# A change to a kernel

A Trainium2 kernel in raw Bass. Each change is traced through the code before it is run; then its result is given, and at the end why.

## The inputs

From the reference program:

~~~python
kernel_name = 'mk_decoder_postln_d1_seqx_r8_bbb4d6'
~~~

The reference program's inputs, by name, type and shape:

~~~text
x: float32 [16, 128, 128]
ctx_1024: float32 [16, 128, 128]
L0_attn_ln_gamma: float32 [128]
L0_attn_ln_beta: float32 [128]
L0_attn_w_qkv: float32 [128, 3072]
L0_attn_w_out: float32 [1024, 128]
L0_attn_b_out: float32 [128]
L0_ffn_gate_w: float32 [128, 8]
L0_ffn_gate_b: float32 [8]
L0_ffn_w1: float32 [8, 128, 512]
L0_ffn_b1: float32 [8, 512]
L0_ffn_w2: float32 [8, 512, 128]
L0_ffn_b2: float32 [8, 128]
L0_ffn_ln_g: float32 [128]
L0_ffn_ln_b: float32 [128]
~~~

## The kernel

This version passes the check below. Parts that the changes do not touch are left out, as marked.

~~~python
# ... lines 1 to 3 stand in the diff
F32 = mybir.dt.float32
F32R = mybir.dt.float32r
U32 = mybir.dt.uint32
ALU = mybir.AluOpType
ACT = mybir.ActivationFunctionType
AX = mybir.AxisListType
B, N, D = 16, 128, 128
H, HD = 16, 64
PAIRS = H // 2
QUADS = H // 4
E, F = 8, 512
FT = F // 128
CHUNK = 512
BLOCK = 512
NBLOCKS = B * N // BLOCK
TPB = BLOCK // N
WCOLS = E * F // B
EPS = 1e-5
INV_TEMP = 1.0 / 0.9
# ... lines 23 to 28 left out
def made(count, most):
    return min(count, most) if isinstance(count, int) else count
class Count:
    def __init__(self, register, times=1, plus=0):
        self.register, self.times, self.plus = register, times, plus
    def __add__(self, n):
        return Count(self.register, self.times, self.plus + n)
    def __sub__(self, n):
        return self + -n
    def __mul__(self, n):
        return Count(self.register, self.times * n, self.plus * n)
    __radd__, __rmul__ = __add__, __mul__
def at(n):
    if isinstance(n, int):
        return n
    value = n.register * n.times if n.times != 1 else n.register
    return value + n.plus if n.plus else value
class Turn:
    def __init__(self, i, parity):
        self.i, self.parity, self.b = i, parity, 2 * i + parity
    def has(self, k):
        return not isinstance(self.b, int) or 0 <= self.b + k < B
    def ring(self, k):
        return (self.parity + k) % 2
def turns(eng, iteration):
    for b in range(-3, 4):
        iteration(Turn(b // 2, b % 2))
    with eng.Fori(0, B // 2 - 4) as i:
        iteration(Turn(Count(i, 1, 2), 0))
# ... lines 58 to 63 stand in the diff
def decoder_kernel(nc, x, ctx_kv, ln_gamma, ln_beta, w_qkv, w_out, b_out, gate_w, gate_b,
                   w1, b1, w2, b2, ffn_g, ffn_b, rope, masks, out):
    with ExitStack() as stack:
        def sb(name, shape, dt=F32):
            return stack.enter_context(nc.sbuf_tensor(name, shape, dt))
        def sem(name):
            return stack.enter_context(nc.semaphore(name))
        gates_dram = nc.dram_tensor("gates_by_expert", (E, B * N), F32, kind="Internal").ap()
        ps = stack.enter_context(nc.psum_tensor("ps", [128, 8, 512], F32))
        proj_ps = [ps[:, 0, :], ps[:, 1, :]]
        turn_ps = ps[:, 2, :]
        score_ps = [ps[:, 3, :], ps[:, 4, :]]
# ... lines 76 to 85 stand in the diff
        ropes = sb("ropes", [128, 2, 2, HD])
        vec_rows = sb("vec_rows", [2 + E * FT, 128])
        vec_cols = sb("vec_cols", [128, 2 + E * FT])
        gamma, beta = vec_cols[:, 0:1], vec_cols[:, 1:2]
        bout_bc = sb("bout_bc", [128, D])
        gateb_bc = sb("gateb_bc", [128, E])
        ffng_bc = sb("ffng_bc", [128, D])
        ffnb_bc = sb("ffnb_bc", [128, D])
# ... lines 94 to 99 stand in the diff
        wout = sb("wout", [128, PAIRS, D])
        w_stage = sb("w_stage", [128, 2, 2, WCOLS])
        w_hi = sb("w_hi", [128, 2, E * F], F32R)
        w_lo = sb("w_lo", [128, 2, E * F], F32R)
        x_all = sb("x_all", [128, B, D])
# ... lines 105 to 130 left out
        x2T = sb("x2T", [128, B * N])
        x2T_hi = sb("x2T_hi", [128, B * N], F32R)
        x2T_lo = sb("x2T_lo", [128, B * N], F32R)
        wqkv_in = [x2T[:, c * CHUNK:(c + 1) * CHUNK] for c in range(4)] + [
            v_sb[:, 1, j * CHUNK:(j + 1) * CHUNK] for j in range(2)]
        g_f = [rope_cos[:, n, :] for n in range(2)]
        g_hi = wqkv_hi[:, 0:4, :]
        g_lo = wqkv_lo[:, 0:4, :]
# ... lines 139 to 141 left out
        logits = sb("logits", [128, B, E])
        top = sb("top", [128, B, 8])
        top_at = sb("top_at", [128, B, 8], U32)
        top_atf = sb("top_atf", [128, B, 2])
        pair_g = sb("pair_g", [128, 4, B])
        hot = sb("hot", [128, 2, B, E])
        gates = sb("gates", [128, B, E])
        gatesT = headsT[0:E, :, :, :].rearrange("p r a b -> p (r a b)")
# ... lines 150 to 152 left out
        class Norm:
# ... lines 154 to 162 left out
            def moments(self, dve, tiles, n):
# ... lines 164 to 171 left out
                dve.tensor_scalar(self.veps[:, 0:k], self.mv[:, :, 1], EPS, None,
                                  ALU.add).then_inc(self.s_veps, 1)
            def root(self, pool, n):
                pool.wait_ge(self.s_veps, at(n))
                k = self.rstd.shape[1]
                pool.tensor_tensor(self.rstd[:, :], self.veps[:, :], half[:, :].to_broadcast([128, k]),
                                   ALU.pow).then_inc(self.s_rstd, 1)
# ... lines 179 to 191 left out
        s_scores = sem("scores_made")
# ... lines 193 to 204 left out
        s_negmax = sem("negmax_made")
# ... lines 206 to 219 left out
        s_exp = sem("exp_made")
# ... lines 221 to 224 left out
        s_x2T_sb = sem("x2T_copied")
# ... lines 226 to 231 left out
        s_x2_lo = sem("x2_lo_made")
        s_w_lo = sem("w_lo_made")
        s_logits = sem("logits_made")
        s_gsteps = sem("gating_steps_done")
        s_gexp = sem("gate_exp_made")
        s_gatesT = sem("gates_transposed")
        s_gatesT_sb = sem("gatesT_copied")
        s_gates_out = sem("gates_stored")
        s_gbc = [sem(f"gates_bc_loaded_{e}") for e in range(E)]
        s_h = sem("hidden_made")
        s_gelu = sem("gelu_made")
        s_g_lo = sem("gelu_lo_made")
        s_oe = sem("expert_out_made")
        s_b2 = sem("b2_part_made")
        s_weighted = sem("expert_weighted")
        s_acc = sem("experts_summed")
# ... lines 248 to 253 left out
        def bcast(v):
            return v.rearrange("(a n) -> a n", a=1).to_broadcast([128, v.shape[0]])
        def store(sp, k):
            sp.wait_ge(s_res, at(k + 1))
            sp.dma_start(out[bass.ds(at(TPB * k), TPB)].rearrange("b p d -> p b d"), res).then_inc(s_out, 16)
        @block.sync
        def _(sp):
            sp.sem_inc(s_out, 16)
            x_t = x.rearrange("b p d -> p b d")
            sp.dma_start(x_all[:, 0:2, :], x_t[:, 0:2, :]).then_inc(s_x[0], 16)
            for c, col in enumerate(CHUNKS):
                sp.dma_start(wqkv_in[c], w_qkv[:, col:col + CHUNK]).then_inc(s_wqkv[c], 16)
            sp.dma_start(x_all[:, 2:B, :], x_t[:, 2:B, :]).then_inc(s_x[1], 16)
            others = [(bout_bc[:, :], bcast(b_out)), (wout[:, :, :], w_out.rearrange("(t p) d -> p t d", p=128)),
                      (cmask[:, :], masks[1]), (iota8[:, :], masks[2][:, 0:E]), (gateb_bc[:, :], bcast(gate_b)),
                      (ffng_bc[:, :], bcast(ffn_g)), (ffnb_bc[:, :], bcast(ffn_b)), (gatew[:, :], gate_w),
                      (b2_rows[:, :], b2)]
            assert 16 * len(others) == CONSTS
            for dst, src in others:
                sp.dma_start(dst, src).then_inc(s_const, 16)
            def iteration(t):
                if t.has(0):
                    r, b = t.ring(0), t.b
                    after(sp, s_w_lo, b - 1)
                    sp.dma_start(w_stage[:, r, 0, :],
                                 w1[at(t.i), :, r * WCOLS:(r + 1) * WCOLS]).then_inc(s_w[r], 16)
                    sp.dma_start(w_stage[:, r, 1, :].rearrange("p (f d) -> p f d", d=D),
                                 w2[at(t.i), r * 2 * 128:(r + 1) * 2 * 128, :].rearrange("(f p) d -> p f d", p=128)
                                 ).then_inc(s_w[r], 16)
                if t.has(-1):
                    r = t.ring(-1)
# ... lines 285 to 292 stand in the diff
                    after(sp, s_weighted, E * (k - 1) + e + 1)
                    sp.dma_start(gates_bc[:, e, :],
# ... lines 295 to 300 stand in the diff
            store(sp, NBLOCKS - 1)
            sp.wait_ge(s_out, 16 * (NBLOCKS + 1))
        @block.scalar
        def _(act):
            for dst, src in [(ident[:, :], masks[0]), (vec_rows[0:1, :], ln_gamma.rearrange("(a n) -> a n", a=1)),
                             (vec_rows[1:2, :], ln_beta.rearrange("(a n) -> a n", a=1)),
                             (vec_rows[2:2 + E * FT, :], b1.rearrange("e (f p) -> (e f) p", p=128))]:
# ... lines 308 to 310 left out
                act.wait_ge(s_wqkv[c], 16)
                act.activation(wqkv_hi[:, c, :], wqkv_in[c], ACT.Copy).then_inc(s_wqkv_hi, 1)
# ... lines 313 to 318 stand in the diff
                for h in range(4):
                    e = act.activation(probs[:, t, h, :], score_ps[t % 2][:, h * N:(h + 1) * N], ACT.Exp,
                                       bias=negmax[:, t, h:h + 1], accum_out=den[:, t, h:h + 1])
                e.then_inc(s_exp, 1)
            def probsT_copy(b, t):
                act.wait_ge(s_probsT, at(4 * b + t + 1))
                after(act, s_pv, 2 * b + t // 2)
# ... lines 326 to 331 left out
            def iteration(t):
# ... lines 333 to 343 left out
                if t.has(2):
                    after(act, s_proj, 6 * (b + 1))
# ... lines 346 to 351 stand in the diff
                if t.has(-1):
                    probsT_copy(b - 1, 3)
# ... lines 354 to 359 stand in the diff
                    rotT_copy(b + 1, t.ring(1), 0)
                if t.has(0):
                    exps(b, 2)
                if t.has(-2):
                    act.wait_ge(s_cneg, at(b - 1))
                    act.activation(cprobs[:, :], cdots[:, :], ACT.Exp, bias=cneg[:, 1:2], scale=CROSS_SCALE,
                                   accum_out=cden[:, 0:1]).then_inc(s_cexp, 1)
                if t.has(-3):
                    act.wait_ge(s_x2T, at(b - 2))
# ... lines 369 to 374 stand in the diff
                    rotT_copy(b + 1, t.ring(1), 1)
                if t.has(0):
# ... lines 377 to 380 left out
                if t.has(1):
                    after(act, s_pv, 2 * b)
# ... lines 383 to 385 left out
                                       ACT.Copy).then_inc(s_v, 1)
                if t.has(0):
# ... lines 388 to 408 stand in the diff
            def wqkv_low(c):
# ... lines 410 to 415 stand in the diff
                o = rot[:, c % 2, :].rearrange("p (h s j) -> p h s j", s=2, j=HD // 2)
                co = rope_cos[:, c % 2, :].rearrange("p (h s j) -> p h s j", s=2, j=HD // 2)
                si = rope_sin[:, c % 2, :].rearrange("p (h s j) -> p h s j", s=2, j=HD // 2)
                pool.tensor_tensor(o[:, :, 0, :], co[:, :, 0, :], si[:, :, 1, :], ALU.add)
                pool.tensor_tensor(o[:, :, 1, :], co[:, :, 1, :], si[:, :, 0, :], ALU.add).then_inc(s_rot, 1)
            def normalise(b, t):
                pool.wait_ge(s_rden, at(4 * b + t + 1))
                pool.tensor_tensor(probs[:, t, :, :], probs[:, t, :, :],
                                   rden[:, t, :].unsqueeze(2).to_broadcast([128, 4, N]),
                                   ALU.mult).then_inc(s_probs, 1)
            def iteration(t):
# ... lines 427 to 437 left out
                if t.has(2):
                    pool.wait_ge(s_xn, at(2 * (b + 3)))
                    pool.tensor_tensor(xn_lo[:, t.ring(2), :], xn_f[:, t.ring(2), :], xn_hi[:, t.ring(2), :],
                                       ALU.subtract).then_inc(s_xn_lo, 1)
                if t.has(-3):
                    pool.wait_ge(s_x2, at(b - 2))
                    pool.tensor_copy(x_all[:, bass.ds(at(b - 3), 1), :], x2[:, t.ring(-3), :].unsqueeze(1)).then_inc(s_x2_kept, 1)
# ... lines 445 to 448 left out
                if isinstance(b, int) and b == -3:
                    wqkv_low(1)
                if isinstance(b, int) and b == -2:
# ... lines 452 to 459 left out
                if t.has(-3):
                    pool.wait_ge(s_x2T_sb, at(2 * (b - 2)))
                    pool.tensor_tensor(x2T_lo[:, bass.ds(at((b - 3) * N), N)], x2T[:, bass.ds(at((b - 3) * N), N)],
                                       x2T_hi[:, bass.ds(at((b - 3) * N), N)], ALU.subtract).then_inc(s_x2_lo, 1)
                if t.has(1):
                    rotate(b + 1, 3)
                if t.has(3):
                    if isinstance(b, int) and b == -3:
                        pool.wait_ge(s_const, CONSTS)
                    pool.wait_ge(s_xc, at(b + 4))
                    pool.tensor_tensor(x_all[:, bass.ds(at(b + 3), 1), :], x_all[:, bass.ds(at(b + 3), 1), :],
                                       bout_bc[:, :].unsqueeze(1), ALU.add).then_inc(s_biased, 1)
                if t.has(0):
# ... lines 473 to 479 stand in the diff
                pool.tensor_tensor(acc, acc, weighted[e % 2], ALU.add).then_inc(s_acc, 1)
            def finish(k):
                norm_f.root(pool, k + 1)
                pool.wait_ge(s_z, at(4 * k + 4))
                pool.tensor_tensor(z2, z1, ffng_bc[:, :].unsqueeze(1).to_broadcast([128, TPB, D]),
                                   ALU.mult).then_inc(s_affine, 1)
                pool.wait_ge(s_affine, at(3 * k + 1))
                pool.tensor_tensor(z2, z2, ffnb_bc[:, :].unsqueeze(1).to_broadcast([128, TPB, D]),
                                   ALU.add).then_inc(s_affine, 1)
                pool.wait_ge(s_affine, at(3 * k + 2))
                pool.tensor_tensor(z2, z2, x_all[:, bass.ds(at(TPB * k), TPB), :], ALU.add).then_inc(s_affine, 1)
                norm_3.root(pool, k + 1)
            def block_of(k, first):
                for e in range(1, E):
                    if e == 2 and not first:
                        finish(k - 1)
                    sum_expert(k, e)
            block_of(0, True)
            with pool.Fori(0, NBLOCKS - 1) as k:
                block_of(Count(k, 1, 1), False)
# ... lines 500 to 505 stand in the diff
                after(dve, s_rot, 4 * b + c - 1)
                p = proj_ps[c % 2].rearrange("p (h j) -> p h j", j=HD)
                for kind, dst in ((COS, rope_cos), (SIN, rope_sin)):
                    table = ropes[:, c % 2, kind, :].unsqueeze(1).to_broadcast([128, CHUNK // HD, HD])
                    ins = dve.tensor_tensor(dst[:, c % 2, :].rearrange("p (h j) -> p h j", j=HD), p, table, ALU.mult)
                ins.then_inc(s_roped, 1)
# ... lines 512 to 515 left out
            def recip(b, t):
                dve.wait_ge(s_exp, at(4 * b + t + 1))
                dve.reciprocal(rden[:, t, :], den[:, t, :]).then_inc(s_rden, 1)
            def heads_copy(b, r, o):
                dve.wait_ge(s_pv, at(2 * b + o + 1))
                dve.tensor_copy(headsT[:, r, 4 * o:4 * o + 4, :].rearrange("p a b -> p (a b)"),
                                pv_ps).then_inc(s_heads, 1)
# ... lines 523 to 528 stand in the diff
                                  ALU.subtract).then_inc(s_wqkv_lo[0], 1)
            def iteration(t):
# ... lines 531 to 535 left out
                if t.has(-3):
                    dve.wait_ge(s_cross, at(b - 2))
                    dve.wait_ge(s_crden, at(b - 2))
                    dve.scalar_tensor_tensor(y2[:, :], small_ps, cden[:, 1:2], x1[:, t.ring(-3), :], ALU.mult,
                                             ALU.add).then_inc(s_y2, 1)
                    dve.wait_ge(s_y2, at(b - 2))
                    norm_2.moments(dve, [y2[:, :]], b - 2)
                if t.has(1):
# ... lines 544 to 549 stand in the diff
                    normed(norm_2, b - 2, x2[:, t.ring(-3), :], y2[:, :]).then_inc(s_x2, 1)
                if t.has(1):
# ... lines 552 to 554 left out
                if t.has(-2):
                    dve.wait_ge(s_dots, at(b - 1))
                    dve.tensor_tensor(cdots[:, :], small_ps, cmask[:, :], ALU.add).then_inc(s_cdots, 1)
                    dve.wait_ge(s_cdots, at(b - 1))
# ... lines 559 to 564 stand in the diff
                    heads_copy(b - 1, t.ring(-1), 1)
                if t.has(1):
                    rope_products(b + 1, 2)
                if t.has(3):
                    if isinstance(b, int):
                        dve.wait_ge(s_x[0 if b + 3 < 2 else 1], 16)
                    norm_x.moments(dve, [x_all[:, bass.ds(at(b + 3), 1), :].rearrange("p a d -> p (a d)")], b + 4)
# ... lines 572 to 575 left out
                if t.has(-1):
                    dve.wait_ge(s_attn, at(b))
                    dve.wait_ge(s_biased, at(b))
                    dve.tensor_tensor(y1[:, :], small_ps, x_all[:, bass.ds(at(b - 1), 1), :].rearrange("p a d -> p (a d)"),
# ... lines 580 to 585 stand in the diff
                    after(dve, s_turned, b + 2)
                    normed(norm_x, b + 4, xc[:, t.ring(3), :],
                           x_all[:, bass.ds(at(b + 3), 1), :].rearrange("p a d -> p (a d)")).then_inc(s_xc, 1)
                if t.has(-1):
                    normed(norm_1, b, x1[:, t.ring(-1), :], y1[:, :]).then_inc(s_x1, 1)
                if t.has(-2):
                    dve.wait_ge(s_cexp, at(b - 1))
# ... lines 593 to 598 stand in the diff
                    wqkv_low(0)
                if isinstance(b, int) and b == -2:
                    wqkv_low(2)
                    wqkv_low(4)
# ... lines 603 to 644 stand in the diff
                after(dve, s_acc, E * k + e - 1)
                dve.tensor_tensor(weighted[e % 2], oe_ps[e % 2], gates_bc[:, e, :], ALU.mult).then_inc(s_weighted, 1)
                if e == 0:
                    dve.wait_ge(s_weighted, at(E * k + 1))
                    dve.wait_ge(s_b2, at(k + 1))
                    after(dve, s_fin, k)
                    dve.tensor_tensor(acc, weighted[0], b2_ps, ALU.add).then_inc(s_acc, 1)
            def finish_stats(k):
                dve.wait_ge(s_fin, at(k + 1))
                norm_f.moments(dve, [fin_ps[:, n * N:(n + 1) * N] for n in range(TPB)], k + 1)
            def finish_norm(k):
                dve.wait_ge(norm_f.s_rstd, at(k + 1))
                for n in range(TPB):
                    dve.tensor_scalar(z1[:, n, :], fin_ps[:, n * N:(n + 1) * N], norm_f.mv[:, n, 0:1],
                                      norm_f.rstd[:, n:n + 1], ALU.subtract, ALU.mult).then_inc(s_z, 1)
            def finish_stats2(k):
                dve.wait_ge(s_affine, at(3 * k + 3))
                norm_3.moments(dve, [z2[:, n, :] for n in range(TPB)], k + 1)
            def finish_norm2(k):
                dve.wait_ge(norm_3.s_rstd, at(k + 1))
                dve.wait_ge(s_out, at(16 * (k + 1)))
                for n in range(TPB):
# ... lines 667 to 696 stand in the diff
            finish_norm(k)
            finish_stats2(k)
            finish_norm2(k)
        @block.tensor
        def _(pe):
            pe.wait_ge(s_first, 16 * 4)
            pe.transpose(probsT_ps[:, 0:2 + E * FT], vec_rows[:, :], ident[0:2 + E * FT, 0:2 + E * FT]).then_inc(s_vecT, 1)
            def project(b, r, c):
                if c == 0:
                    pe.wait_ge(s_xn_lo, at(b + 1))
                if c < 2:
                    after(pe, s_v, 2 * b + c - 1)
                else:
                    pe.wait_ge(s_roped, at(4 * b + c - 1))
                if isinstance(b, int) and b == 0:
# ... lines 712 to 716 left out
            def turned_copied(b):
                after(pe, s_x1ctxT_sb, made(b - 1, B))
                after(pe, s_xn, made(2 * (b + 3), 2 * B))
            def transpose_rot(b, c):
                pe.wait_ge(s_rot, at(4 * b + c + 1))
                after(pe, s_rotT_sb, 4 * b + c)
                if c == 0 and isinstance(b, int):
                    turned_copied(b - 1)
                if c == 1:
                    after(pe, s_x2T_sb, 2 * (b - 3))
                if c == 2:
                    after(pe, s_cprobsT_sb, b - 2)
                if c == 3:
                    turned_copied(b)
                for p in range(4):
                    ins = pe.transpose(turn_ps[:, p * N:(p + 1) * N], rot[:, c % 2, p * 128:(p + 1) * 128], ident[:, :])
                ins.then_inc(s_rotT, 1)
            def turn_three(t):
# ... lines 735 to 739 left out
                if t.has(-2):
                    pe.wait_ge(s_x1, at(b - 1))
                    pe.wait_ge(s_ctx[t.ring(-2)], at(16 * t.i))
                    pe.transpose(turn_ps[:, 0:N], x1[:, t.ring(-2), :], ident[:, :])
                    ins = pe.transpose(turn_ps[:, N:2 * N], ctx_in[:, t.ring(-2), :], ident[:, :])
                if t.has(2):
                    pe.wait_ge(s_xc, at(b + 3))
                    ins = pe.transpose(turn_ps[:, 2 * N:3 * N], xc[:, t.ring(2), :], ident[:, :])
                ins.then_inc(s_turned, 1)
            def scores(b, r, t):
                pe.wait_ge(s_rotT_sb, at(4 * b + (2 if t < 2 else 4)))
                after(pe, s_exp, 4 * b + t - 1)
                for j in range(4):
                    pair, side = head_of(t, j)
                    rows = slice(HD * side, HD * side + HD)
                    ins = pe.matmul(score_ps[t % 2][:, j * N:(j + 1) * N], rotT[rows, r, 0, pair, :],
                                    rotT[rows, r, 1, pair, :], start=True, stop=True)
                ins.then_inc(s_scores, 1)
            def transpose_probs(b, t):
                pe.wait_ge(s_probs, at(4 * b + t + 1))
                after(pe, s_probsT_sb, 4 * b + t)
                for j in range(4):
                    ins = pe.transpose(probsT_ps[:, j * N:(j + 1) * N], probs[:, t, j, :], ident[:, :])
                ins.then_inc(s_probsT, 1)
            def values(b, r, o):
                pe.wait_ge(s_probsT_sb, at(4 * b + 2 * o + 2))
                pe.wait_ge(s_v, at(2 * b + 2))
                after(pe, s_heads, 2 * b + o)
                for j in range(8):
# ... lines 769 to 771 left out
                    ins = pe.matmul(pv_ps[HD * side:HD * side + HD, (j // 2) * N:(j // 2 + 1) * N],
# ... lines 773 to 784 stand in the diff
                if t.has(-3):
                    pe.wait_ge(s_cprobsT_sb, at(b - 2))
                    after(pe, s_y1, made(b - 1, B))
# ... lines 788 to 790 left out
                if t.has(1):
# ... lines 792 to 797 stand in the diff
                    transpose_probs(b - 1, 3)
                if t.has(0):
                    transpose_rot(b, 3)
                if t.has(-2):
                    pe.wait_ge(s_x1ctxT_sb, at(b - 1))
                    after(pe, s_y2, b - 2)
# ... lines 804 to 809 stand in the diff
                    values(b - 1, t.ring(-1), 1)
# ... lines 811 to 815 left out
                if t.has(-1):
                    pe.wait_ge(s_heads, at(2 * b))
                    after(pe, s_cdots, b - 1)
                    if isinstance(b, int) and b == 1:
                        pe.wait_ge(s_const, CONSTS)
                    for p in range(PAIRS):
                        ins = pe.matmul(small_ps, headsT[:, t.ring(-1), p, :], wout[:, p, :], start=(p == 0),
                                        stop=(p == PAIRS - 1))
                    ins.then_inc(s_attn, 1)
                if t.has(-3):
                    pe.wait_ge(s_x2, at(b - 2))
                    after(pe, s_rotT_sb, made(4 * (b + 1) + 1, 4 * B))
# ... lines 828 to 833 stand in the diff
                if t.has(1):
# ... lines 835 to 837 left out
                if t.has(-2):
                    pe.wait_ge(s_cexp, at(b - 1))
# ... lines 840 to 907 stand in the diff
def shape_constants():
    import numpy as np
# ... lines 910 to 919 left out
def kernel(**inputs):
    import numpy as _np
    import concourse.bacc as _bacc
    from concourse import mybir as _mybir
    from concourse.bass_utils import run_bass_kernel_spmd as _run
# ... lines 925 to 930 left out
    args.append(nc.dram_tensor("out_0_dram", (B, N, D), F32, kind="ExternalOutput").ap())
# ... lines 932 to 934 left out
~~~

## The check

Each version is built for the chip and then run in the instruction-level simulator with its race detector on. The run must end, and the outputs must be finite and agree with the reference within bounds. A version can fail by a data race, a semaphore race, a deadlock, NaN or inf, wrong values, a read of memory that it has not written, or a refusal by the build. The simulator fills memory that was never written with NaN and refuses most reads of bytes that still belong to an earlier tile.

## Change 1, to the kernel above

~~~diff
--- before.py
+++ after.py
@@ -1,3 +1,4 @@
+import math
 from contextlib import ExitStack
 import concourse.bass as bass
 from concourse import mybir
@@ -58,6 +59,8 @@
         iteration(Turn(Count(i, 1, 2), 1))
     for b in range(B - 4, B + 3):
         iteration(Turn(b // 2, b % 2))
+def drained(b, slot):
+    return (b, slot) if isinstance(b, int) and b >= B else None
 def after(eng, sem, count):
     if not isinstance(count, int) or count > 0:
         eng.wait_ge(sem, at(count))
@@ -76,10 +79,12 @@
         probsT_ps = ps[:, 5, :]
         pv_ps = ps[:, 6, :]
         small_ps = ps[:, 7, 0:N]
-        h_ps = [ps[:, n, :] for n in range(4)]
+        h_ps = [ps[:, n, :] for n in (0, 1, 3, 6)]
         oe_ps = [ps[:, 4, :], ps[:, 5, :]]
-        b2_ps = ps[:, 6, :]
+        b2_ps = ps[:, 2, :]
         fin_ps = ps[:, 7, :]
+        logits_ps = [oe_ps[0], fin_ps]
+        gatesT_ps = [oe_ps[0], oe_ps[1], h_ps[3], fin_ps]
         ident = sb("ident", [128, 128])
         cmask = sb("cmask", [128, 128])
         iota8 = sb("iota8", [128, E])
@@ -94,6 +99,7 @@
         gatew = sb("gatew", [128, E])
         b2_rows = sb("b2_rows", [E, D])
         half = sb("half", [128, 1])
+        euler = sb("euler", [128, 1])
         hold = sb("hold", [128, 1])
         wqkv_hi = sb("wqkv_hi", [128, 6, CHUNK], F32R)
         wqkv_lo = sb("wqkv_lo", [128, 6, CHUNK], F32R)
@@ -285,8 +291,8 @@
                     after(sp, s_cross, t.b - 2)
                     sp.dma_start(ctx_in[:, r, :], ctx_kv[at(t.b - 1)]).then_inc(s_ctx[r], 16)
             turns(sp, iteration)
-            sp.wait_ge(s_gatesT_sb, TPB)
-            sp.dma_start(gates_dram, gatesT[:, :]).then_inc(s_gates_out, 16)
+            sp.wait_ge(s_gatesT_sb, 1)
+            sp.dma_start(gates_dram[:, 0:BLOCK], gatesT[:, 0:BLOCK]).then_inc(s_gates_out, 16)
             sp.wait_ge(s_gates_out, 16)
             def gates_of(k):
                 for e in range(E):
@@ -295,6 +301,9 @@
                                  gates_dram[e:e + 1, bass.ds(at(BLOCK * k), BLOCK)].to_broadcast([128, BLOCK])
                                  ).then_inc(s_gbc[e], 16)
             gates_of(0)
+            sp.wait_ge(s_gatesT_sb, NBLOCKS)
+            sp.dma_start(gates_dram[:, BLOCK:B * N], gatesT[:, BLOCK:B * N]).then_inc(s_gates_out, 16)
+            sp.wait_ge(s_gates_out, 32)
             with sp.Fori(0, NBLOCKS - 1) as k:
                 gates_of(Count(k, 1, 1))
                 store(sp, Count(k))
@@ -313,6 +322,17 @@
             wqkv_high(0)
             wqkv_high(1)
             act.wait_ge(s_vec, 1)
+            def gelu(k, s):
+                act.wait_ge(s_h, at(E * FT * k + s + 1))
+                after(act, s_g_lo, E * FT * k + s - 1)
+                after(act, s_oe, E * FT * k + s - 3)
+                b1_col = vec_cols[:, 2 + s:3 + s]
+                act.activation(g_f[s % 2], h_ps[s % 4], ACT.Gelu, bias=b1_col).then_inc(s_gelu, 1)
+                act.activation(g_hi[:, s % 4, :], h_ps[s % 4], ACT.Gelu, bias=b1_col).then_inc(s_gelu, 1)
+            early = {(B + 1, 2): 0, (B + 1, 3): 1, (B + 2, 0): 2, (B + 2, 1): 3, (B + 2, 3): 4}
+            def drain(b, slot):
+                if drained(b, slot) in early:
+                    gelu(0, early[b, slot])
             def exps(b, t):
                 act.wait_ge(s_negmax, at(4 * b + t + 1))
                 after(act, s_probsT, 4 * (b - 1) + t + 1)
@@ -346,6 +366,7 @@
                     for xn in (xn_f, xn_hi):
                         act.activation(xn[:, t.ring(2), :], turn_ps[:, 2 * N:3 * N], ACT.Identity, bias=beta,
                                        scale=gamma).then_inc(s_xn, 1)
+                drain(b, 0)
                 if isinstance(b, int) and b == -2:
                     for c in range(2, 6):
                         wqkv_high(c)
@@ -354,6 +375,7 @@
                 if t.has(0):
                     rotT_copy(b, t.ring(0), 3)
                     exps(b, 1)
+                drain(b, 1)
                 if t.has(0):
                     probsT_copy(b, 0)
                 if t.has(1):
@@ -369,6 +391,7 @@
                     for x2_turned in (x2T, x2T_hi):
                         act.activation(x2_turned[:, bass.ds(at((b - 3) * N), N)], turn_ps[:, 0:N],
                                        ACT.Copy).then_inc(s_x2T_sb, 1)
+                drain(b, 2)
                 if t.has(0):
                     probsT_copy(b, 1)
                 if t.has(1):
@@ -388,21 +411,13 @@
                     act.wait_ge(s_w[t.ring(0)], at(32 * (t.i + 1)))
                     act.activation(w_hi[:, :, bass.ds(at(b * WCOLS), WCOLS)], w_stage[:, t.ring(0), :, :],
                                    ACT.Copy).then_inc(s_w_hi, 1)
+                drain(b, 3)
             turns(act, iteration)
-            act.wait_ge(s_gsteps, GATE_DIFF)
-            act.activation(pair_g[:, 1, :], pair_g[:, 0, :], ACT.Exp).then_inc(s_gexp, 1)
-            def block_of(k):
+            for s in range(len(early), E * FT):
+                gelu(0, s)
+            with act.Fori(0, NBLOCKS - 1) as k:
                 for s in range(E * FT):
-                    act.wait_ge(s_h, at(E * FT * k + s + 1))
-                    after(act, s_g_lo, E * FT * k + s - 1)
-                    after(act, s_oe, E * FT * k + s - 3)
-                    b1_col = vec_cols[:, 2 + s:3 + s]
-                    act.activation(g_f[s % 2], h_ps[s % 4], ACT.Gelu, bias=b1_col).then_inc(s_gelu, 1)
-                    act.activation(g_hi[:, s % 4, :], h_ps[s % 4], ACT.Gelu,
-                                   bias=b1_col).then_inc(s_gelu, 1)
-            block_of(0)
-            with act.Fori(0, NBLOCKS - 1) as k:
-                block_of(Count(k, 1, 1))
+                    gelu(Count(k, 1, 1), s)
         @block.gpsimd
         def _(pool):
             pool.wait_ge(s_half, 1)
@@ -410,6 +425,11 @@
                 pool.wait_ge(s_wqkv_hi, c + 1)
                 pool.tensor_tensor(wqkv_lo[:, c, :], wqkv_in[c], wqkv_hi[:, c, :],
                                    ALU.subtract).then_inc(s_wqkv_lo[1], 1)
+            def gate_exp(part):
+                pool.wait_ge(s_gsteps, GATE_STEPS * part + GATE_DIFF)
+                n0, n1 = ROUTED[part]
+                pool.tensor_tensor(pair_g[:, 1, n0:n1], euler[:, :].to_broadcast([128, n1 - n0]), pair_g[:, 0, n0:n1],
+                                   ALU.pow).then_inc(s_gexp, 1)
             def rotate(b, c):
                 pool.wait_ge(s_roped, at(4 * b + c + 1))
                 after(pool, s_rotT, 4 * b + c - 1)
@@ -473,7 +493,10 @@
                     pool.wait_ge(s_w_hi, at(b + 1))
                     pool.tensor_tensor(w_lo[:, :, bass.ds(at(b * WCOLS), WCOLS)], w_stage[:, t.ring(0), :, :],
                                        w_hi[:, :, bass.ds(at(b * WCOLS), WCOLS)], ALU.subtract).then_inc(s_w_lo, 1)
+                if drained(b, 3) == (B, 3):
+                    gate_exp(0)
             turns(pool, iteration)
+            gate_exp(1)
             def sum_expert(k, e):
                 pool.wait_ge(s_weighted, at(E * k + e + 1))
                 pool.wait_ge(s_acc, at(E * k + e))
@@ -500,6 +523,7 @@
             finish(NBLOCKS - 1)
         @block.vector
         def _(dve):
+            dve.memset(euler[:, :], math.e)
             dve.memset(half[:, :], -0.5).then_inc(s_half, 1)
             def rope_products(b, c):
                 dve.wait_ge(s_proj, at(6 * b + c + 1))
@@ -523,6 +547,69 @@
             def normed(norm, n, dst, src):
                 dve.wait_ge(norm.s_rstd, at(n))
                 return dve.tensor_scalar(dst, src, norm.mv[:, 0, 0:1], norm.rstd[:, 0:1], ALU.subtract, ALU.mult)
+            def gate_step(n, ins):
+                ins.then_inc(s_gsteps, 1)
+                dve.wait_ge(s_gsteps, n)
+            def two_largest(part):
+                n, (n0, n1) = GATE_STEPS * part, ROUTED[part]
+                dve.wait_ge(s_logits, part + 1)
+                lg = logits[:, n0:n1, :]
+                gate_step(n + 1, dve.tensor_tensor(lg, logits_ps[part][:, n0 * E:n1 * E].rearrange("p (t e) -> p t e", e=E),
+                                                   gateb_bc[:, :].unsqueeze(1).to_broadcast([128, n1 - n0, E]), ALU.add))
+                gate_step(n + 2, dve.tensor_scalar(lg, lg, INV_TEMP, None, ALU.mult))
+                for t in range(n0, n1):
+                    ins = dve.max(top[:, t, :], logits[:, t, :])
+                gate_step(n + 3, ins)
+            def largest_experts(part):
+                n, (n0, n1) = GATE_STEPS * part, ROUTED[part]
+                gate_step(n + 4, dve.tensor_tensor(pair_g[:, 0, n0:n1], top[:, n0:n1, 1], top[:, n0:n1, 0], ALU.subtract))
+                for t in range(n0, n1):
+                    ins = dve.max_index(top_at[:, t, :], top[:, t, :], logits[:, t, :])
+                gate_step(n + 5, ins)
+                gate_step(n + 6, dve.tensor_copy(top_atf[:, n0:n1, :], top_at[:, n0:n1, 0:2]))
+            def gate_pair(part):
+                n, (n0, n1) = GATE_STEPS * part, ROUTED[part]
+                dve.wait_ge(s_gexp, part + 1)
+                d, e, g0, g1 = (pair_g[:, j, n0:n1] for j in range(4))
+                gate_step(n + 7, dve.tensor_scalar(d, e, 1.0, None, ALU.add))
+                gate_step(n + 8, dve.reciprocal(g0, d))
+                gate_step(n + 9, dve.tensor_tensor(g1, e, g0, ALU.mult))
+            def gates_of(part):
+                n, (n0, n1) = GATE_STEPS * part, ROUTED[part]
+                full = [128, n1 - n0, E]
+                for j in range(2):
+                    ins = dve.tensor_tensor(hot[:, j, n0:n1, :], iota8[:, :].unsqueeze(1).to_broadcast(full),
+                                            top_atf[:, n0:n1, j:j + 1].to_broadcast(full), ALU.is_equal)
+                gate_step(n + 10, ins)
+                for j in range(2):
+                    ins = dve.tensor_tensor(hot[:, j, n0:n1, :], hot[:, j, n0:n1, :],
+                                            pair_g[:, 2 + j, n0:n1].unsqueeze(2).to_broadcast(full), ALU.mult)
+                gate_step(n + 11, ins)
+                gate_step(n + 12, dve.tensor_tensor(gates[:, n0:n1, :], hot[:, 0, n0:n1, :], hot[:, 1, n0:n1, :], ALU.add))
+            def gates_copy(k):
+                dve.wait_ge(s_gatesT, at(k + 1))
+                dve.tensor_copy(gatesT[:, k * BLOCK:(k + 1) * BLOCK], gatesT_ps[k][0:E, :]).then_inc(s_gatesT_sb, 1)
+            def gelu_low(k, s):
+                dve.wait_ge(s_gelu, at(2 * (E * FT * k + s) + 2))
+                after(dve, s_oe, E * FT * k + s - 3)
+                dve.tensor_tensor(g_lo[:, s % 4, :], g_f[s % 2], g_hi[:, s % 4, :],
+                                  ALU.subtract).then_inc(s_g_lo, 1)
+            early = {(B + 1, 3): 0, (B + 2, 0): 1, (B + 2, 1): 2, (B + 2, 2): 3, (B + 2, 3): 4}
+            def drain(b, slot):
+                here = drained(b, slot)
+                if here == (B, 0):
+                    two_largest(0)
+                if here == (B, 1):
+                    largest_experts(0)
+                if here == (B + 1, 0):
+                    gate_pair(0)
+                if here == (B + 1, 1):
+                    gates_of(0)
+                if here == (B + 1, 3):
+                    for k in range(NBLOCKS - 1):
+                        gates_copy(k)
+                if here in early:
+                    gelu_low(0, early[here])
             def wqkv_low(c):
                 dve.wait_ge(s_wqkv_hi, c + 1)
                 dve.tensor_tensor(wqkv_lo[:, c, :], wqkv_in[c], wqkv_hi[:, c, :],
@@ -544,6 +631,7 @@
                     rope_products(b + 1, 0)
                 if t.has(0):
                     recip(b, 0)
+                drain(b, 0)
                 if t.has(0):
                     row_max(b, 1)
                 if t.has(-3):
@@ -559,6 +647,7 @@
                     dve.tensor_reduce(cneg[:, 0:1], cdots[:, :], AX.X, ALU.max, negate=True).then_inc(s_cmax, 1)
                     dve.wait_ge(s_cmax, at(b - 1))
                     dve.tensor_scalar(cneg[:, 1:2], cneg[:, 0:1], CROSS_SCALE, None, ALU.mult).then_inc(s_cneg, 1)
+                drain(b, 1)
                 if t.has(0):
                     row_max(b, 2)
                 if t.has(-1):
@@ -580,6 +669,7 @@
                                       ALU.add).then_inc(s_y1, 1)
                     dve.wait_ge(s_y1, at(b))
                     norm_1.moments(dve, [y1[:, :]], b)
+                drain(b, 2)
                 if t.has(0):
                     row_max(b, 3)
                 if t.has(3):
@@ -593,6 +683,7 @@
                     dve.reciprocal(cden[:, 1:2], cden[:, 0:1]).then_inc(s_crden, 1)
                 if t.has(0):
                     recip(b, 3)
+                drain(b, 3)
                 if isinstance(b, int) and b == -3:
                     dve.wait_ge(s_vecT, 1)
                     dve.tensor_copy(vec_cols[:, :], probsT_ps[:, 0:2 + E * FT]).then_inc(s_vec, 1)
@@ -603,42 +694,6 @@
                     dve.wait_ge(s_rope, 16)
                     dve.wait_ge(s_const, CONSTS)
             turns(dve, iteration)
-            steps = [0]
-            def step(ins):
-                ins.then_inc(s_gsteps, 1)
-                steps[0] += 1
-                dve.wait_ge(s_gsteps, steps[0])
-            dve.wait_ge(s_logits, 1)
-            step(dve.tensor_tensor(logits[:, :, :], b2_ps[:, 0:B * E].rearrange("p (t e) -> p t e", e=E),
-                                   gateb_bc[:, :].unsqueeze(1).to_broadcast([128, B, E]), ALU.add))
-            step(dve.tensor_scalar(logits[:, :, :], logits[:, :, :], INV_TEMP, None, ALU.mult))
-            for n in range(B):
-                ins = dve.max(top[:, n, :], logits[:, n, :])
-            step(ins)
-            step(dve.tensor_tensor(pair_g[:, 0, :], top[:, :, 1], top[:, :, 0], ALU.subtract))
-            assert steps[0] == GATE_DIFF
-            for n in range(B):
-                ins = dve.max_index(top_at[:, n, :], top[:, n, :], logits[:, n, :])
-            step(ins)
-            step(dve.tensor_copy(top_atf[:, :, :], top_at[:, :, 0:2]))
-            for j in range(2):
-                ins = dve.tensor_tensor(hot[:, j, :, :], iota8[:, :].unsqueeze(1).to_broadcast([128, B, E]),
-                                        top_atf[:, :, j:j + 1].to_broadcast([128, B, E]), ALU.is_equal)
-            step(ins)
-            dve.wait_ge(s_gexp, 1)
-            step(dve.tensor_scalar(pair_g[:, 0, :], pair_g[:, 1, :], 1.0, None, ALU.add))
-            step(dve.reciprocal(pair_g[:, 2, :], pair_g[:, 0, :]))
-            step(dve.tensor_tensor(pair_g[:, 3, :], pair_g[:, 1, :], pair_g[:, 2, :], ALU.mult))
-            for j in range(2):
-                ins = dve.tensor_tensor(hot[:, j, :, :], hot[:, j, :, :],
-                                        pair_g[:, 2 + j, :].unsqueeze(2).to_broadcast([128, B, E]), ALU.mult)
-            step(ins)
-            step(dve.tensor_tensor(gates[:, :, :], hot[:, 0, :, :], hot[:, 1, :, :], ALU.add))
-            assert steps[0] == GATES_MADE
-            def gates_copy(k):
-                dve.wait_ge(s_gatesT, at(k + 1))
-                dve.tensor_copy(gatesT[:, k * BLOCK:(k + 1) * BLOCK],
-                                (b2_ps, fin_ps)[k % 2][0:E, :]).then_inc(s_gatesT_sb, 1)
             def weigh(k, e):
                 dve.wait_ge(s_oe, at(E * FT * k + FT * (e + 1)))
                 dve.wait_ge(s_gbc[e], at(16 * (k + 1)))
@@ -667,30 +722,36 @@
                     ins = dve.tensor_scalar(res[:, n, :], z2[:, n, :], norm_3.mv[:, n, 0:1],
                                             norm_3.rstd[:, n:n + 1], ALU.subtract, ALU.mult)
                 ins.then_inc(s_res, 1)
-            def block_of(k, first):
+            def step(k, s):
+                gelu_low(k, s)
+                if s % FT == 2 and s > FT:
+                    weigh(k, s // FT - 1)
+            for s in range(len(early), E * FT):
+                step(0, s)
+                if s == 9:
+                    two_largest(1)
+                if s == 11:
+                    largest_experts(1)
+                if s == 13:
+                    gate_pair(1)
+                if s == 15:
+                    gates_of(1)
+                if s == 19:
+                    gates_copy(NBLOCKS - 1)
+            with dve.Fori(0, NBLOCKS - 1) as i:
+                k = Count(i, 1, 1)
                 for s in range(E * FT):
-                    dve.wait_ge(s_gelu, at(2 * (E * FT * k + s) + 2))
-                    after(dve, s_oe, E * FT * k + s - 3)
-                    dve.tensor_tensor(g_lo[:, s % 4, :], g_f[s % 2], g_hi[:, s % 4, :],
-                                      ALU.subtract).then_inc(s_g_lo, 1)
-                    if first and s < TPB:
-                        gates_copy(s)
-                    if s % FT == 2 and s > FT:
-                        weigh(k, s // FT - 1)
-                    if not first:
-                        if s == 2:
-                            weigh(k - 1, E - 1)
-                        if s == 9:
-                            finish_stats(k - 1)
-                        if s == 12:
-                            finish_norm(k - 1)
-                        if s == 17:
-                            finish_stats2(k - 1)
-                        if s == 20:
-                            finish_norm2(k - 1)
-            block_of(0, True)
-            with dve.Fori(0, NBLOCKS - 1) as k:
-                block_of(Count(k, 1, 1), False)
+                    step(k, s)
+                    if s == 2:
+                        weigh(k - 1, E - 1)
+                    if s == 9:
+                        finish_stats(k - 1)
+                    if s == 12:
+                        finish_norm(k - 1)
+                    if s == 17:
+                        finish_stats2(k - 1)
+                    if s == 20:
+                        finish_norm2(k - 1)
             k = NBLOCKS - 1
             weigh(k, E - 1)
             finish_stats(k)
@@ -773,12 +834,66 @@
                                     v_sb[:, r, h * HD:(h + 1) * HD], probsT[:, quad % 2, j // 2, :],
                                     start=True, stop=True)
                 ins.then_inc(s_pv, 1)
+            def hidden(k, s):
+                e, f = s // FT, s % FT
+                after(pe, s_gelu, 2 * (E * FT * k + s - 3))
+                if isinstance(k, int) and k == 0 and s == 3:
+                    pe.wait_ge(s_gatesT_sb, 3)
+                hi, lo = (w[:, 0, s * 128:(s + 1) * 128] for w in (w_hi, w_lo))
+                x_hi, x_lo = (a[:, bass.ds(at(BLOCK * k), BLOCK)] for a in (x2T_hi, x2T_lo))
+                pe.matmul(h_ps[s % 4], hi, x_hi, start=True, stop=False)
+                pe.matmul(h_ps[s % 4], hi, x_lo, start=False, stop=False)
+                pe.matmul(h_ps[s % 4], lo, x_hi, start=False, stop=True).then_inc(s_h, 1)
+            def expert_out(k, s):
+                e, f = s // FT, s % FT
+                pe.wait_ge(s_g_lo, at(E * FT * k + s + 1))
+                if f == 0:
+                    after(pe, s_weighted, E * k + e - 1)
+                    if isinstance(k, int) and k == 0 and e < 2:
+                        pe.wait_ge(s_gatesT_sb, e + 1)
+                hi, lo = (w[:, 1, s * 128:(s + 1) * 128] for w in (w_hi, w_lo))
+                pe.matmul(oe_ps[e % 2], hi, g_hi[:, s % 4, :], start=(f == 0), stop=False)
+                pe.matmul(oe_ps[e % 2], lo, g_hi[:, s % 4, :], start=False, stop=False)
+                pe.matmul(oe_ps[e % 2], hi, g_lo[:, s % 4, :], start=False, stop=(f == FT - 1)).then_inc(s_oe, 1)
+            def step(k, s):
+                hidden(k, s)
+                if s >= LAG:
+                    expert_out(k, s - LAG)
+                elif not isinstance(k, int):
+                    expert_out(k - 1, E * FT - LAG + s)
+            def router(part):
+                n0, n1 = ROUTED[part]
+                pe.wait_ge(s_x2T_sb, 2 * n1)
+                for n in range(n0, n1):
+                    ins = pe.matmul(logits_ps[part][:, n * E:(n + 1) * E], x2T[:, n * N:(n + 1) * N], gatew[:, :],
+                                    start=True, stop=True)
+                ins.then_inc(s_logits, 1)
+            def transpose_gates(k):
+                pe.wait_ge(s_gsteps, GATE_STEPS * (1 if TPB * k < ROUTED[0][1] else 2))
+                for n in range(TPB):
+                    ins = pe.transpose(gatesT_ps[k][0:E, n * N:(n + 1) * N], gates[:, TPB * k + n, :], ident[:, :])
+                ins.then_inc(s_gatesT, 1)
+            early = {(B + 1, 0): 0, (B + 1, 1): 1, (B + 1, 2): 2, (B + 2, 0): 3, (B + 2, 1): 4, (B + 2, 3): 5}
+            def drain(b, slot):
+                here = drained(b, slot)
+                if here == (B + 1, 0):
+                    pe.wait_ge(s_x2_lo, TPB)
+                    pe.wait_ge(s_w_lo, B)
+                if here == (B + 1, 3):
+                    for k in range(NBLOCKS - 1):
+                        transpose_gates(k)
+                if here in early:
+                    step(0, early[here])
             def iteration(t):
                 b = t.b
                 if t.has(0):
                     scores(b, t.ring(0), 0)
                 if t.has(-1):
                     values(b - 1, t.ring(-1), 0)
+                if drained(b, 0) == (B, 0):
+                    pe.wait_ge(s_exp, 4 * B)
+                    router(0)
+                if t.has(-1):
                     transpose_probs(b - 1, 2)
                 if t.has(0):
                     transpose_rot(b, 2)
@@ -792,6 +907,7 @@
                     project(b + 1, t.ring(1), 1)
                 if t.has(-2) or t.has(2):
                     turn_three(t)
+                drain(b, 0)
                 if t.has(0):
                     scores(b, t.ring(0), 1)
                 if t.has(-1):
@@ -804,6 +920,7 @@
                     pe.matmul(small_ps, x1ctxT[:, 0, :], x1ctxT[:, 1, :], start=True, stop=True).then_inc(s_dots, 1)
                 if t.has(1):
                     project(b + 1, t.ring(1), 2)
+                drain(b, 1)
                 if t.has(0):
                     scores(b, t.ring(0), 2)
                 if t.has(-1):
@@ -828,6 +945,7 @@
                     if isinstance(b, int):
                         turned_copied(b)
                     pe.transpose(turn_ps[:, 0:N], x2[:, t.ring(-3), :], ident[:, :]).then_inc(s_x2T, 1)
+                drain(b, 2)
                 if t.has(0):
                     scores(b, t.ring(0), 3)
                     transpose_probs(b, 1)
@@ -840,68 +958,45 @@
                     after(pe, s_rotT_sb, made(4 * (b + 1) + 2, 4 * B))
                     after(pe, s_x2T_sb, 2 * (b - 2))
                     pe.transpose(turn_ps[:, 0:N], cprobs[:, :], ident[:, :]).then_inc(s_cprobsT, 1)
+                drain(b, 3)
             turns(pe, iteration)
-            pe.wait_ge(s_x2T_sb, 2 * B)
-            for n in range(B):
-                ins = pe.matmul(b2_ps[:, n * E:(n + 1) * E], x2T[:, n * N:(n + 1) * N], gatew[:, :], start=True, stop=True)
-            ins.then_inc(s_logits, 1)
-            pe.wait_ge(s_x2_lo, B)
-            pe.wait_ge(s_w_lo, B)
-            def hidden(k, s):
-                e, f = s // FT, s % FT
-                after(pe, s_gelu, 2 * (E * FT * k + s - 3))
-                hi, lo = (w[:, 0, s * 128:(s + 1) * 128] for w in (w_hi, w_lo))
-                x_hi, x_lo = (a[:, bass.ds(at(BLOCK * k), BLOCK)] for a in (x2T_hi, x2T_lo))
-                pe.matmul(h_ps[s % 4], hi, x_hi, start=True, stop=False)
-                pe.matmul(h_ps[s % 4], hi, x_lo, start=False, stop=False)
-                pe.matmul(h_ps[s % 4], lo, x_hi, start=False, stop=True).then_inc(s_h, 1)
-            def expert_out(k, s):
-                e, f = s // FT, s % FT
-                pe.wait_ge(s_g_lo, at(E * FT * k + s + 1))
-                if f == 0:
-                    after(pe, s_weighted, E * k + e - 1)
-                hi, lo = (w[:, 1, s * 128:(s + 1) * 128] for w in (w_hi, w_lo))
-                pe.matmul(oe_ps[e % 2], hi, g_hi[:, s % 4, :], start=(f == 0), stop=False)
-                pe.matmul(oe_ps[e % 2], lo, g_hi[:, s % 4, :], start=False, stop=False)
-                pe.matmul(oe_ps[e % 2], hi, g_lo[:, s % 4, :], start=False, stop=(f == FT - 1)).then_inc(s_oe, 1)
-            def transpose_gates(k):
-                if k == 0:
-                    pe.wait_ge(s_gsteps, GATES_MADE)
-                after(pe, s_gatesT_sb, k - 1)
-                for n in range(TPB):
-                    ins = pe.transpose((b2_ps, fin_ps)[k % 2][0:E, n * N:(n + 1) * N], gates[:, TPB * k + n, :], ident[:, :])
-                ins.then_inc(s_gatesT, 1)
             def transpose_sum(k):
                 pe.wait_ge(s_acc, at(E * (k + 1)))
                 for n in range(TPB):
                     ins = pe.transpose(fin_ps[:, n * N:(n + 1) * N], acc[:, n * N:(n + 1) * N], ident[:, :])
                 ins.then_inc(s_fin, 1)
-            def block_of(k, first):
+            def add_b2(k):
+                after(pe, s_acc, E * (k - 1) + 1)
+                pe.matmul(b2_ps, b2_rows[:, :], gatesT[:, bass.ds(at(BLOCK * k), BLOCK)], start=True,
+                          stop=True).then_inc(s_b2, 1)
+            for s in range(len(early), E * FT):
+                step(0, s)
+                if s == len(early):
+                    pe.wait_ge(s_x2T_sb, 2 * B)
+                    add_b2(0)
+                if s == 8:
+                    router(1)
+                if s == 18:
+                    transpose_gates(NBLOCKS - 1)
+            pe.wait_ge(s_x2_lo, B)
+            pe.wait_ge(s_gatesT_sb, NBLOCKS)
+            with pe.Fori(0, NBLOCKS - 1) as i:
+                k = Count(i, 1, 1)
                 for s in range(E * FT):
-                    hidden(k, s)
-                    if s >= 2:
-                        expert_out(k, s - 2)
-                    elif not first:
-                        expert_out(k - 1, E * FT - 2 + s)
-                    if first and s < TPB:
-                        transpose_gates(s)
+                    step(k, s)
                     if s == 4:
-                        pe.wait_ge(s_gatesT_sb, TPB)
-                        after(pe, s_acc, E * (k - 1) + 1)
-                        pe.matmul(b2_ps, b2_rows[:, :], gatesT[:, bass.ds(at(BLOCK * k), BLOCK)], start=True,
-                                  stop=True).then_inc(s_b2, 1)
-                    if s == 5 and not first:
+                        add_b2(k)
+                    if s == 6:
                         transpose_sum(k - 1)
-            block_of(0, True)
-            with pe.Fori(0, NBLOCKS - 1) as k:
-                block_of(Count(k, 1, 1), False)
             k = NBLOCKS - 1
-            expert_out(k, E * FT - 2)
-            expert_out(k, E * FT - 1)
+            for s in range(E * FT - LAG, E * FT):
+                expert_out(k, s)
             transpose_sum(k)
+LAG = 3
 CONSTS = 16 * 9
+ROUTED = [(0, B - TPB), (B - TPB, B)]
+GATE_STEPS = 12
 GATE_DIFF = 4
-GATES_MADE = 12
 _INS = ['x', 'ctx_1024', 'L0_attn_ln_gamma', 'L0_attn_ln_beta', 'L0_attn_w_qkv', 'L0_attn_w_out', 'L0_attn_b_out',
         'L0_ffn_gate_w', 'L0_ffn_gate_b', 'L0_ffn_w1', 'L0_ffn_b1', 'L0_ffn_w2', 'L0_ffn_b2', 'L0_ffn_ln_g',
         'L0_ffn_ln_b']
~~~

### Trace

1. The diff, in order.
- Import of `math`; helper `drained(b, slot)`, which is None unless `b` is an int of at least 16.
- PSUM map: `h_ps` moves to banks 0, 1, 3, 6. `b2_ps` moves to bank 2. `logits_ps` uses banks 4 and 7. `gatesT_ps` uses banks 4, 5, 6, 7.
- New SBUF `euler` [128,1].
- SP: gates are stored in two pieces, on `s_gatesT_sb` 1 and 4; `s_gates_out` reaches 16, then 32.
- ACT: `gelu` with early slots; the gate Exp is removed.
- Pool: `gate_exp(part)` by pow, at (16,3) and after the turns.
- DVE: `euler` memset; gating in two parts of 12 steps; early `gelu_low`; block 0 peeled.
- PE: early `step`, `router(part)`, `transpose_gates`; `LAG` is 3; block 0 peeled; `transpose_sum` at s==6.
- Constants `ROUTED` = [(0,12),(12,16)], `GATE_STEPS` = 12; `GATES_MADE` is dropped.

2. Python values. `turns` yields ints 12..18 at the end, so the drains fire for b = 16, 17, 18 only. In the register loop `drained` gives None, and `None in early` is False. `Count` supports `E * FT * k + s - 3` and `k - 1`. `LAG` is read at call time. No printed line still uses `GATES_MADE`.

3. `router(0)` at PE (16,0). It writes bank 4 columns 0..95; bank 4 was `score_ps[1]`. Could ACT still be reading scores? `pe.wait_ge(s_exp, 4 * B)` is 64, so all exps are done, and the row maxima come before them. `x2T` batches 0..11 need `s_x2T_sb` 24, reached by iteration 14. Can the wait on 64 hang? The wait precedes `transpose_probs(15,2)`. `exps(15,3)` itself needs negmax from DVE iteration 15 and `s_probsT` 60, both earlier. Its place on ACT is left out; DVE runs `recip(b, 3)` inside iteration b, which points to ACT iteration 15. No cycle is printed.

4. Gating part 0. DVE (16,0) runs steps 1–3 and (16,1) runs 4–6. Before (16,0), DVE waits on `s_cross` 14, which PE issues after `router(0)`; `router(0)` needs nothing from DVE iteration 16. Pool (16,3) waits for gsteps 4, made at DVE (16,1). `gate_pair(0)` at (17,0) waits for `s_gexp` 1 and overwrites `pair_g[:,0]` only after Pool has read it. Steps 7–12 finish at (17,1). Each `gate_step` waits for its own number; the Trainium skill says the DRAIN does not make a same-engine read-after-write safe.

5. `euler`. Its memset carries no increment; the following memset of `half` does. Can Pool see it unwritten? The Trainium skill describes VectorE's queue as strict FIFO, with the next op not starting until the pipe empties, and Pool waits `s_half` 1 first and reads `euler` far later. The operand order is base, exponent, as in `veps` pow `half`, so the result is e^(top1 - top0), with a non-positive exponent and no overflow. Both operands are SBUF, legal for Pool.

6. Banks of the early hidden products.
- `hidden(0)` and `hidden(1)` at (17,0) and (17,1) use banks 0 and 1. The last readers are the V copies of batch 15; `pe.wait_ge(s_v, at(2 * b + 2))` = 32 in `values(15, …)`, iteration 16, closes both.
- `hidden(2)` uses bank 3: closed by `s_exp` 64.
- `hidden(3)` at (18,0) uses bank 6: `pe.wait_ge(s_gatesT_sb, 3)`.
- `transpose_gates(0..2)` at (17,3) use banks 4, 5, 6. Bank 4's logits were read before gsteps 12. Bank 5 was copied before `values(15,1)`, which waits `s_probsT_sb` 64. Bank 6 was copied, since PE waits `s_heads` 32 at b = 16.

7. Inputs of the early steps. `s_x2_lo` 4 covers columns 0..511, and Pool waited for `x2T_hi` before producing it. `s_w_lo` 16 covers all 4096 weight columns. `g_f` aliases `rope_cos`: its last reader is `rotate(15,3)`, ordered to ACT through `s_rot`, `s_rotT` and the copies. `g_hi` and `g_lo` alias the QKV weights, last read by `project` in PE iteration 14, before `s_h` 1.

8. `gatesT` aliases `headsT`. DVE writes columns 0..1535 at (17,3). The attention product of batch 15 reads ring 1, columns 1024..2047. DVE waited `s_attn` 16 in iteration 16, so those reads are finished.

9. The early chain.
- ACT: gelu 0 (17,2), 1 (17,3), 2 (18,0), 3 (18,1), 4 (18,3).
- DVE: low 0 (17,3), 1 (18,0), 2 (18,1), 3 (18,2), 4 (18,3).
- DVE (17,3) needs PE's transposes at (17,3), which need gsteps 12 from DVE (17,1), and sit behind the `cprobs` transpose, which needs ACT's exp and `s_x2T_sb` 30; both precede ACT's drain 2.
- PE step 3 (18,0) needs g_lo 1 and gatesT_sb 3: DVE (17,3).
- ACT gelu(2) needs g_lo 1. Gelu(3) needs h 4 from PE (18,0) and g_lo 2 from DVE (18,0), which needs gelu 4 from ACT (17,3).
- PE step 4 needs g_lo 2; step 5 at (18,3) needs g_lo 3 from DVE (18,1).
- ACT (18,3) needs h 5 and oe 1. Every edge points backward.

10. LAG 3. `hidden(s)` needs gelu(s-4), `expert_out(s-3)` needs low(s-3), and gelu(s) needs oe(s-4). With four slots nothing is overwritten early. `g_f` has two slots and waits for low(s-2). `weigh(k,e)` sits at s = 4e+6, where PE issues `expert_out(4e+3)`, exactly its `s_oe` count. Expert 7 is at s==2 of the next block, where PE issues index 31. These agree.

11. Rest of block 0. `add_b2(0)` after s==6 waits `s_x2T_sb` 32, so ACT has left bank 2, and PE has already seen gatesT_sb 3. DVE's `weigh(0,0)` at s==6 waits for it; PE does not wait for that result there. `router(1)` at s==8 uses bank 7 columns 96..127; x2T 15 implies y2 15 was read out of bank 7. DVE reads at s==9. Pool's `gate_exp(1)` needs gsteps 16 at DVE s==11. Is Pool's late `sum_expert(0,1)` a hang? DVE first needs `s_acc` 2 at s==18, after s==11. Gates part 1 ends at s==15; PE transposes at 18; DVE copies at 19.

12. Steady blocks. `transpose_sum(k-1)` at s==6 writes bank 7; PE waited gatesT_sb 4 before the loop. It needs acc of expert 7, weighed at DVE s==2. DVE's `after(dve, s_fin, k)` at s==6 needs only that transpose, whose preceding step needs g_lo 4. `add_b2(k)` at s==4 waits for the previous bank 2 read. The tail issues 29, 30, 31, then the sum.

13. SP. `gates_of(0)` reads columns 0..511 after `s_gates_out` 16. The second store writes 512..2047, disjoint though interleaved by row, then 32 is awaited before any later load; the two increments are never in flight together. The placement of `gates_bc` is left out. Its load now starts after (17,3); the large attention buffers printed are last read in iteration 16 or before.

14. Weighing. No fault was followed to the end. The riskiest new access is `hidden(3)` into bank 6, just used for transposed gates, closed by `pe.wait_ge(s_gatesT_sb, 3)`. What remains are left-out lines: the alias of `gates_bc` and the place of `exps(b, 3)`. The forecast is a pass.

Verdict before the run: it passes the check (chance of passing: 83 in 100).

### Result

The version passed the check.

## Why change 1 passed

A near version failed with a data race:

~~~text
PsumBankConflict: PSUM bank conflict (core 0): DVE READ(ps) and the earlier PE WRITE(ps) both use PSUM bank 4, partitions 0-31, and nothing orders them: the earlier instruction is PE instruction #1514 and engine DVE is only synchronized with PE instructions through #1502.
Prior Instruction I-5098 :  PE Matmult out=[dt.float32@ps_set+2096:[[4096, 128], [1, 8]]] in=[dt.float32@gatew_set:[[8, 128], [1, 8]], dt.float32@x2T_set+768:[[2048, 128], [1, 128]]] start_tensor_calc=True stop_tensor_calc=True tile_size=(128, 128) tile_position=(0, 0) 
[cut]
~~~

From that version to this one:

~~~diff
--- before.py
+++ after.py
@@ -887,10 +887,12 @@
             def iteration(t):
                 b = t.b
+                if t.has(0):
+                    scores(b, t.ring(0), 0)
+                if t.has(-1):
+                    values(b - 1, t.ring(-1), 0)
                 if drained(b, 0) == (B, 0):
+                    pe.wait_ge(s_exp, 4 * B)
                     router(0)
-                if t.has(0):
-                    scores(b, t.ring(0), 0)
-                if t.has(-1):
-                    values(b - 1, t.ring(-1), 0)
+                if t.has(-1):
                     transpose_probs(b - 1, 2)
                 if t.has(0):
~~~

The easiest place to break was bank 4 at b = 16. `router(0)` writes the logits into `oe_ps[0]`, which is also `score_ps[1]`, the bank holding batch 15's last scores (t = 3).

In this version `pe.wait_ge(s_exp, 4 * B)` stands before `router(0)`. The count of 64 includes `exps(15, 3)`. That call itself waits for `s_negmax` 64, so both the row maximum on DVE and the exponentials on ACT have left the bank.

The near version has neither this wait nor the later placement. Its message names a PE matmul at offset 2096, which is 2048 + 48 (bank 4, column 48), with `x2T` offset 768. That is the router's n = 6. The DVE instruction is not printed. It is likely batch 15's row maximum over t = 3, because DVE was synchronized with PE only through #1502, before the write #1514.

Moving `values(15, 0)` ahead would not be enough alone: its `s_probsT_sb` 62 does not cover t = 3.

The message gives the rule that nothing may leave two engines unordered on one bank and quadrant. The PSUM page of the Trainium skill says the same. The waits that satisfy it come from the code.

On a chip. No chip run of this version is shown, and a pass in the simulator leaves that open.

The trace in hindsight. The forecast was right. Step 3 decided it: it asked who still reads bank 4 and closed the question with `s_exp` 64 and the row maxima before it. Step 5 closed `euler` partly on the DVE pipe emptying, which the skill says is no visibility fence. Pool's wait on `s_half` 1, whose increment is on the DVE memset behind it, closes it, and so does Pool's wait on `s_gsteps` 4, far later in DVE's stream. Step 14 ranked bank 6 as riskiest, while the near run broke at bank 4. Step 3 rested on the left-out place of `exps(b, 3)` and the left-out row maximum, and step 13 on the left-out `gates_bc`. In the simulator, the pass settles the doubts about a hang and about `gates_bc`.

To carry over. When a drain-phase matmul reuses a PSUM bank from the main loop, find the last reader on every other engine and the count that covers its final tile. A wait that covers only the earlier tiles does not protect the bank.
